# Waits before the transpose of the row maxima in the drain of the cross-attention pipeline (TensorE stream, PSUM bank 1)

A Trainium2 kernel in raw Bass, reviewed for correctness before it was run.

## The reference

~~~python
import numpy as np
import jax
import jax.numpy as jnp
def _softmax(x, axis=-1):
    return jax.nn.softmax(x, axis=axis)
def _gelu(x):
    return jax.nn.gelu(x, approximate=True)
def _silu(x):
    return jax.nn.silu(x)
def _sigmoid(x):
    return jax.nn.sigmoid(x)
def _layernorm(x, axis=-1, eps=1e-05):
    m = jnp.mean(x, axis=axis, keepdims=True)
    v = jnp.var(x, axis=axis, keepdims=True)
    return (x - m) / jnp.sqrt(v + eps)
def _scatter_add(tgt, idx, src, axis=0):
    return tgt.at[idx].add(src)
def _segment_sum(src, seg, n):
    return jax.ops.segment_sum(src, seg, n)
kernel_name = 'mk_xattn_ffn_d1_seqx_r8_6b2e9e'
def setup_inputs(seed: int=0):
    np.random.seed(seed)
    _w = jnp.asarray
    def _rec_inputs():
        import jax
        import jax.numpy as jnp
        _rk = jax.random.key(seed)
        x = 7.22e-05 + 1 * jax.random.normal(jax.random.fold_in(_rk, 1), (32, 128, 128), jnp.float32)
        _lenS = 128 - jax.random.randint(jax.random.fold_in(_rk, 7), (32,), 0, max(1, 128 // 4) + 1, jnp.int32)
        _lenS2 = 128 - jax.random.randint(jax.random.fold_in(_rk, 8), (32,), 0, max(1, 128 // 4) + 1, jnp.int32)
        _ctx_1024P = jax.random.normal(jax.random.fold_in(_rk, 11), (32, 16, 128), jnp.float32)
        _ctx_1024c = jax.random.dirichlet(jax.random.fold_in(_rk, 511), 0.3 * jnp.ones((16,), jnp.float32), (32, 128))
        _ctx_1024t = jnp.einsum('bsk,bkd->bsd', _ctx_1024c, _ctx_1024P)
        _ctx_1024t = _ctx_1024t * jax.lax.rsqrt(jnp.mean(jnp.square(_ctx_1024t)) + 1e-12) * 0.953939
        ctx_1024 = 4.13588e-05 + 0.999923 * (_ctx_1024t + 0.3 * jax.random.normal(jax.random.fold_in(_rk, 611), (32, 128, 128), jnp.float32))
        return (x, ctx_1024)
    x, ctx_1024 = _rec_inputs()
    def _L0_xattn_setup():
        import jax, jax.numpy as jnp
        import numpy as np
        D_MODEL = 128
        NUM_HEADS = 16
        HEAD_DIM = D_MODEL // NUM_HEADS
        MAX_SEQ = 64
        def rope_tables(seq_len, dim):
            inv_freq = 1.0 / 10000.0 ** (jnp.arange(0, dim, 2, dtype=jnp.float32) / dim)
            t = jnp.arange(seq_len, dtype=jnp.float32)
            freqs = jnp.einsum('i,j->ij', t, inv_freq)
            emb = jnp.concatenate([freqs, freqs], axis=-1)
            return (jnp.cos(emb), jnp.sin(emb))
        def rotate_half(x):
            x1, x2 = jnp.split(x, 2, axis=-1)
            return jnp.concatenate([-x2, x1], axis=-1)
        key = jax.random.key(seed)
        ks = jax.random.split(key, 12)
        B, S, D = (16, 64, D_MODEL)
        s = 1.0 / np.sqrt(D)
        inp = {'query': jax.random.normal(ks[0], (B, S, D), jnp.float32), 'key': jax.random.normal(ks[1], (B, S, D), jnp.float32), 'value': jax.random.normal(ks[2], (B, S, D), jnp.float32), 'Wq': jax.random.normal(ks[3], (D, D), jnp.float32) * s, 'bq': jnp.zeros((D,), jnp.float32), 'Wk': jax.random.normal(ks[4], (D, D), jnp.float32) * s, 'bk': jnp.zeros((D,), jnp.float32), 'Wv': jax.random.normal(ks[5], (D, D), jnp.float32) * s, 'bv': jnp.zeros((D,), jnp.float32), 'Wo': jax.random.normal(ks[6], (D, D), jnp.float32) * s, 'bo': jnp.zeros((D,), jnp.float32)}
        return inp
    _L0_xattn_all = _L0_xattn_setup()
    _L0_xattn_in = {k: v for k, v in _L0_xattn_all.items() if k in ('Wq', 'bq', 'Wk', 'bk', 'Wv', 'bv', 'Wo', 'bo')}
    del _L0_xattn_all
    def _L0_ffn_setup():
        import jax, jax.numpy as jnp
        import numpy as np
        DIM = 128
        DEPTH = 2
        HEADS = 8
        DIM_HEAD = 64
        WINDOW = 64
        INNER = HEADS * DIM_HEAD
        HID = int(DIM * 4 * 2 / 3)
        B, N = (2, 1024)
        QK_SCALE = 8.0
        def shift_token(t):
            t1, t2 = jnp.split(t, 2, axis=-1)
            t2 = jnp.pad(t2, ((0, 0), (1, 0), (0, 0)))[:, :-1]
            return jnp.concatenate([t1, t2], axis=-1)
        def l2norm(t):
            return t / jnp.clip(jnp.linalg.norm(t, axis=-1, keepdims=True), 1e-12)
        def rotate_half(x):
            x1, x2 = jnp.split(x, 2, axis=-1)
            return jnp.concatenate([-x2, x1], axis=-1)
        def rotary_xpos(q, k):
            n = q.shape[-2]
            half_idx = jnp.arange(0, DIM_HEAD, 2, dtype=jnp.float32)
            inv_freq = 1.0 / 10000.0 ** (half_idx / DIM_HEAD)
            t = jnp.arange(n, dtype=jnp.float32)
            freqs = t[:, None] * inv_freq[None, :]
            freqs = jnp.concatenate([freqs, freqs], axis=-1)
            base = (half_idx + 0.4 * DIM_HEAD) / (1.4 * DIM_HEAD)
            power = (t - n // 2) / float(WINDOW // 2)
            scale = base[None, :] ** power[:, None]
            scale = jnp.concatenate([scale, scale], axis=-1)
            cos, sin = (jnp.cos(freqs), jnp.sin(freqs))
            q = q * cos * scale + rotate_half(q) * sin * scale
            k = k * cos / scale + rotate_half(k) * sin / scale
            return (q, k)
        def local_attention(q, k, v):
            b, h, n, d = q.shape
            w = n // WINDOW
            bq = q.reshape(b, h, w, WINDOW, d) * QK_SCALE
            bk = k.reshape(b, h, w, WINDOW, d)
            bv = v.reshape(b, h, w, WINDOW, d)
            def look_around(t):
                p = jnp.pad(t, ((0, 0), (0, 0), (1, 0), (0, 0), (0, 0)))
                return jnp.concatenate([p[:, :, :w], p[:, :, 1:]], axis=3)
            bk, bv = (look_around(bk), look_around(bv))
            bt = jnp.arange(n).reshape(w, WINDOW)
            btp = jnp.pad(bt, ((1, 0), (0, 0)), constant_values=-1)
            btk = jnp.concatenate([btp[:w], btp[1:]], axis=1)
            sim = jnp.einsum('bhwid,bhwjd->bhwij', bq, bk)
            i = bt[:, :, None]
            j = btk[:, None, :]
            mask = (i < j) | (i > j + WINDOW) | (j == -1)
            sim = jnp.where(mask, -jnp.finfo(sim.dtype).max, sim)
            attn = jax.nn.softmax(sim, axis=-1)
            out = jnp.einsum('bhwij,bhwjd->bhwid', attn, bv)
            return out.reshape(b, h, n, d)
        def _layer(x, wqkv, qs, ksc, wo, lg, lb, w1, b1, w2, b2):
            b, n, _ = x.shape
            h = shift_token(x)
            qkv = h @ wqkv
            q, k, v = jnp.split(qkv, 3, axis=-1)
            to_heads = lambda t: t.reshape(b, n, HEADS, DIM_HEAD).transpose(0, 2, 1, 3)
            q, k, v = (to_heads(q), to_heads(k), to_heads(v))
            q = l2norm(q) * qs
            k = l2norm(k) * ksc
            q, k = rotary_xpos(q, k)
            o = local_attention(q, k, v)
            o = o.transpose(0, 2, 1, 3).reshape(b, n, INNER)
            x = x + o @ wo
            h = shift_token(x)
            mu = h.mean(-1, keepdims=True)
            var = h.var(-1, keepdims=True)
            h = (h - mu) / jnp.sqrt(var + 1e-05) * lg + lb
            h = h @ w1 + b1
            a, g = jnp.split(h, 2, axis=-1)
            h = a * jax.nn.gelu(g, approximate=False)
            x = x + h @ w2 + b2
            return x
        key = jax.random.key(seed)
        ks = jax.random.split(key, 6)
        return {'x': jax.random.normal(ks[0], (B, N, DIM), jnp.float32), 'wqkv': jax.random.normal(ks[1], (DEPTH, DIM, 3 * INNER), jnp.float32) * 0.02, 'q_scale': jnp.ones((DEPTH, DIM_HEAD), jnp.float32), 'k_scale': jnp.ones((DEPTH, DIM_HEAD), jnp.float32), 'wo': jax.random.normal(ks[2], (DEPTH, INNER, DIM), jnp.float32) * 0.02, 'ln_g': jnp.ones((DEPTH, DIM), jnp.float32), 'ln_b': jnp.zeros((DEPTH, DIM), jnp.float32), 'w1': jax.random.normal(ks[3], (DEPTH, DIM, 2 * HID), jnp.float32) * 0.02, 'b1': jnp.zeros((DEPTH, 2 * HID), jnp.float32), 'w2': jax.random.normal(ks[4], (DEPTH, HID, DIM), jnp.float32) * 0.02, 'b2': jnp.zeros((DEPTH, DIM), jnp.float32)}
    _L0_ffn_all = _L0_ffn_setup()
    _L0_ffn_in = {k: v for k, v in _L0_ffn_all.items() if k in ('wqkv', 'q_scale', 'k_scale', 'wo', 'ln_g', 'ln_b', 'w1', 'b1', 'w2', 'b2')}
    del _L0_ffn_all
    return {'x': x, 'ctx_1024': ctx_1024, 'L0_xattn_Wq': _L0_xattn_in['Wq'], 'L0_xattn_bq': _L0_xattn_in['bq'], 'L0_xattn_Wk': _L0_xattn_in['Wk'], 'L0_xattn_bk': _L0_xattn_in['bk'], 'L0_xattn_Wv': _L0_xattn_in['Wv'], 'L0_xattn_bv': _L0_xattn_in['bv'], 'L0_xattn_Wo': _L0_xattn_in['Wo'], 'L0_xattn_bo': _L0_xattn_in['bo'], 'L0_ffn_wqkv': _L0_ffn_in['wqkv'], 'L0_ffn_q_scale': _L0_ffn_in['q_scale'], 'L0_ffn_k_scale': _L0_ffn_in['k_scale'], 'L0_ffn_wo': _L0_ffn_in['wo'], 'L0_ffn_ln_g': _L0_ffn_in['ln_g'], 'L0_ffn_ln_b': _L0_ffn_in['ln_b'], 'L0_ffn_w1': _L0_ffn_in['w1'], 'L0_ffn_b1': _L0_ffn_in['b1'], 'L0_ffn_w2': _L0_ffn_in['w2'], 'L0_ffn_b2': _L0_ffn_in['b2']}
def reference(x, ctx_1024, L0_xattn_Wq, L0_xattn_bq, L0_xattn_Wk, L0_xattn_bk, L0_xattn_Wv, L0_xattn_bv, L0_xattn_Wo, L0_xattn_bo, L0_ffn_wqkv, L0_ffn_q_scale, L0_ffn_k_scale, L0_ffn_wo, L0_ffn_ln_g, L0_ffn_ln_b, L0_ffn_w1, L0_ffn_b1, L0_ffn_w2, L0_ffn_b2):
    import jax
    import jax.numpy as jnp
    def _L0_xattn_ref(query, key, value, Wq, bq, Wk, bk, Wv, bv, Wo, bo):
        import jax, jax.numpy as jnp
        import numpy as np
        D_MODEL = 128
        NUM_HEADS = 16
        HEAD_DIM = D_MODEL // NUM_HEADS
        MAX_SEQ = 64
        def rope_tables(seq_len, dim):
            inv_freq = 1.0 / 10000.0 ** (jnp.arange(0, dim, 2, dtype=jnp.float32) / dim)
            t = jnp.arange(seq_len, dtype=jnp.float32)
            freqs = jnp.einsum('i,j->ij', t, inv_freq)
            emb = jnp.concatenate([freqs, freqs], axis=-1)
            return (jnp.cos(emb), jnp.sin(emb))
        def rotate_half(x):
            x1, x2 = jnp.split(x, 2, axis=-1)
            return jnp.concatenate([-x2, x1], axis=-1)
        B, S, D = query.shape
        H, Hd = (NUM_HEADS, HEAD_DIM)
        scale = Hd ** (-0.5)
        def proj(x, W, b):
            y = jnp.einsum('bsd,ed->bse', x, W) + b
            return y.reshape(B, S, H, Hd).transpose(0, 2, 1, 3)
        q = proj(query, Wq, bq)
        k = proj(key, Wk, bk)
        v = proj(value, Wv, bv)
        cos, sin = rope_tables(S, Hd)
        cos = cos[None, None]
        sin = sin[None, None]
        q = q * cos + rotate_half(q) * sin
        k = k * cos + rotate_half(k) * sin
        attn = jnp.einsum('bhqd,bhkd->bhqk', q, k) * scale
        attn_w = jax.nn.softmax(attn, axis=-1)
        out = jnp.einsum('bhqk,bhkd->bhqd', attn_w, v)
        out = out.transpose(0, 2, 1, 3).reshape(B, S, D)
        out = jnp.einsum('bsd,ed->bse', out, Wo) + bo
        return out
    def _L0_ffn_ref(x, wqkv, q_scale, k_scale, wo, ln_g, ln_b, w1, b1, w2, b2):
        import jax, jax.numpy as jnp
        import numpy as np
        DIM = 128
        DEPTH = 2
        HEADS = 8
        DIM_HEAD = 64
        WINDOW = 64
        INNER = HEADS * DIM_HEAD
        HID = int(DIM * 4 * 2 / 3)
        B, N = (2, 1024)
        QK_SCALE = 8.0
        def shift_token(t):
            t1, t2 = jnp.split(t, 2, axis=-1)
            t2 = jnp.pad(t2, ((0, 0), (1, 0), (0, 0)))[:, :-1]
            return jnp.concatenate([t1, t2], axis=-1)
        def l2norm(t):
            return t / jnp.clip(jnp.linalg.norm(t, axis=-1, keepdims=True), 1e-12)
        def rotate_half(x):
            x1, x2 = jnp.split(x, 2, axis=-1)
            return jnp.concatenate([-x2, x1], axis=-1)
        def rotary_xpos(q, k):
            n = q.shape[-2]
            half_idx = jnp.arange(0, DIM_HEAD, 2, dtype=jnp.float32)
            inv_freq = 1.0 / 10000.0 ** (half_idx / DIM_HEAD)
            t = jnp.arange(n, dtype=jnp.float32)
            freqs = t[:, None] * inv_freq[None, :]
            freqs = jnp.concatenate([freqs, freqs], axis=-1)
            base = (half_idx + 0.4 * DIM_HEAD) / (1.4 * DIM_HEAD)
            power = (t - n // 2) / float(WINDOW // 2)
            scale = base[None, :] ** power[:, None]
            scale = jnp.concatenate([scale, scale], axis=-1)
            cos, sin = (jnp.cos(freqs), jnp.sin(freqs))
            q = q * cos * scale + rotate_half(q) * sin * scale
            k = k * cos / scale + rotate_half(k) * sin / scale
            return (q, k)
        def local_attention(q, k, v):
            b, h, n, d = q.shape
            w = n // WINDOW
            bq = q.reshape(b, h, w, WINDOW, d) * QK_SCALE
            bk = k.reshape(b, h, w, WINDOW, d)
            bv = v.reshape(b, h, w, WINDOW, d)
            def look_around(t):
                p = jnp.pad(t, ((0, 0), (0, 0), (1, 0), (0, 0), (0, 0)))
                return jnp.concatenate([p[:, :, :w], p[:, :, 1:]], axis=3)
            bk, bv = (look_around(bk), look_around(bv))
            bt = jnp.arange(n).reshape(w, WINDOW)
            btp = jnp.pad(bt, ((1, 0), (0, 0)), constant_values=-1)
            btk = jnp.concatenate([btp[:w], btp[1:]], axis=1)
            sim = jnp.einsum('bhwid,bhwjd->bhwij', bq, bk)
            i = bt[:, :, None]
            j = btk[:, None, :]
            mask = (i < j) | (i > j + WINDOW) | (j == -1)
            sim = jnp.where(mask, -jnp.finfo(sim.dtype).max, sim)
            attn = jax.nn.softmax(sim, axis=-1)
            out = jnp.einsum('bhwij,bhwjd->bhwid', attn, bv)
            return out.reshape(b, h, n, d)
        def _layer(x, wqkv, qs, ksc, wo, lg, lb, w1, b1, w2, b2):
            b, n, _ = x.shape
            h = shift_token(x)
            qkv = h @ wqkv
            q, k, v = jnp.split(qkv, 3, axis=-1)
            to_heads = lambda t: t.reshape(b, n, HEADS, DIM_HEAD).transpose(0, 2, 1, 3)
            q, k, v = (to_heads(q), to_heads(k), to_heads(v))
            q = l2norm(q) * qs
            k = l2norm(k) * ksc
            q, k = rotary_xpos(q, k)
            o = local_attention(q, k, v)
            o = o.transpose(0, 2, 1, 3).reshape(b, n, INNER)
            x = x + o @ wo
            h = shift_token(x)
            mu = h.mean(-1, keepdims=True)
            var = h.var(-1, keepdims=True)
            h = (h - mu) / jnp.sqrt(var + 1e-05) * lg + lb
            h = h @ w1 + b1
            a, g = jnp.split(h, 2, axis=-1)
            h = a * jax.nn.gelu(g, approximate=False)
            x = x + h @ w2 + b2
            return x
        for l in range(DEPTH):
            x = _layer(x, wqkv[l], q_scale[l], k_scale[l], wo[l], ln_g[l], ln_b[l], w1[l], b1[l], w2[l], b2[l])
        return x
    x = x + _L0_xattn_ref(_layernorm(x, axis=-1), ctx_1024, ctx_1024, L0_xattn_Wq, L0_xattn_bq, L0_xattn_Wk, L0_xattn_bk, L0_xattn_Wv, L0_xattn_bv, L0_xattn_Wo, L0_xattn_bo)
    x = x + _L0_ffn_ref(_layernorm(x, axis=-1), L0_ffn_wqkv, L0_ffn_q_scale, L0_ffn_k_scale, L0_ffn_wo, L0_ffn_ln_g, L0_ffn_ln_b, L0_ffn_w1, L0_ffn_b1, L0_ffn_w2, L0_ffn_b2)
    return x
_drawn_inputs = setup_inputs
def setup_inputs(seed=0):
    import zlib
    import numpy as np
    out = dict(_drawn_inputs(seed))
    spreads = {'L0_xattn_bq': (0.0, 0.409),
     'L0_xattn_bk': (0.0, 0.8),
     'L0_xattn_bv': (0.0, 0.1),
     'L0_xattn_bo': (0.0, 0.1),
     'L0_ffn_q_scale': (1.0, 0.6),
     'L0_ffn_k_scale': (1.0, 0.6),
     'L0_ffn_ln_g': (1.0, 0.6),
     'L0_ffn_ln_b': (0.0, 0.8),
     'L0_ffn_b1': (0.0, 0.8),
     'L0_ffn_b2': (0.0, 0.671)}
    factors = {'L0_ffn_w1': 6.608, 'L0_ffn_w2': 6.542}
    for name, (base, spread) in spreads.items():
        noise = np.random.default_rng([zlib.crc32(name.encode()), seed]).standard_normal(out[name].shape)
        drawn = base * np.exp(spread * noise) if base else spread * noise
        out[name] = jnp.asarray(drawn.astype(out[name].dtype))
    for name, factor in factors.items():
        out[name] = (out[name] * factor).astype(out[name].dtype)
    return out
~~~

## The kernel before

This version deadlocked:

~~~text
DeadlockException: Deadlock detected!
simulate(): machine quiescent with 11 timeline(s) still parked — deadlock:
  core 0 I-1162: parked on DeviceAcquire { device: Engine { engine: PE, component: WAIT_STAGE }, role: OTHER, parts: DeviceParts { mask: 65535, mode: 0 } }
  core 0 I-1162: parked on SemWait { wait: SyncWait { sync_type: semaphore, id: 125, ant_name: Some("x_bias"), wait_mode: sem_ge_imm, wait_value: Some(37), wait_reg: None }, receive_overhead_ns: 29 }
  core 0 I-1164: parked on DeviceAcquire { device: Engine { engine: PE, component: WAIT_STAGE }, role: OTHER, parts: DeviceParts { mask: 65535, mode: 0 } }
  core 0 I-1166: parked on DeviceAcquire { device: Engine { engine: PE, component: WAIT_STAGE }, role: OTHER, parts: DeviceParts { mask: 65535, mode: 0 } }
  core 0 I-134: parked on SemWait { wait: SyncWait { sync_type: semaphore, id: 158, ant_name: Some("l_qk"), wait_mode: sem_ge_reg, wait_value: None, wait_reg: Some("SP_tmp_131") }, receive_overhead_ns: 0 }
  core 0 I-2445: parked on SemWait { wait: SyncWait { sync_type: semaphore, id: 139, ant_name: Some("x_topt"), wait_mode: sem_ge_imm, wait_value: Some(35), wait_reg: None }, receive_overhead_ns: 4 }
  core 0 I-3522: parked on SemWait { wait: SyncWait { sync_type: semaphore, id: 148, ant_name: Some("x_wo"), wait_mode: sem_ge_imm, wait_value: Some(34), wait_reg: None }, receive_overhead_ns: 11 }
[cut]
~~~

Parts that the change does not touch are left out, as marked.

~~~python
from contextlib import ExitStack
import concourse.bass as bass
from concourse import mybir
fp32 = mybir.dt.float32
bf16 = mybir.dt.bfloat16
ALU = mybir.AluOpType
ACT = mybir.ActivationFunctionType
AX = mybir.AxisListType
LEAD = 4
class Signal:
    def __init__(self, sem, per):
        self.sem, self.per = sem, per
def after(signal, g, k=None):
    return (g + LEAD) * signal.per + (signal.per if k is None else k)
def pipeline(eng, step, count, lags):
    head = lags + lags % 2
    for t in range(head):
        step(t, t % 2, lambda lag, t=t: lag <= t)
    with eng.Fori(head // 2, count // 2) as pair:
        step(2 * pair, 0, lambda lag: True)
        step(2 * pair + 1, 1, lambda lag: True)
    for t in range(count, count + lags):
        step(t, t % 2, lambda lag, t=t: t - lag < count)
def build(nc, ins, out):
    x, ctx_in = ins["x"], ins["ctx_1024"]
    NS, T, D = x.shape
    HX, DX = 16, 8
    HL, DL = 8, 64
    LAYERS = ins["L0_ffn_wqkv"].shape[0]
    INNER = HL * DL
    HID = ins["L0_ffn_w2"].shape[1]
    NJ = (HID + 127) // 128
    REST = HID - 128 * (NJ - 1)
    CH = 4
    EPS = 1e-5
    SCALE_X = float(DX) ** -0.5
    SCALE_L = 8.0
    NG, GW, SLOTS = HX // 2, 2 * DX, 6
    KG = SLOTS * GW
    HIGH, MID, LOW = (slice(0, 3), slice(2, 5)), (slice(3, 6, 2), slice(0, 6, 5)), (4, 1)
    X_STAT, X_PROJ, X_ROT, X_SCORE, X_WEIGH, X_OUT, X_Y = range(7)
    L_PROJ, L_ROT, L_SCORE, L_WEIGH = range(4)
    F_STAT, F_NORM, F_UP, F_DOWN = range(4)
    with ExitStack() as ctx:
        def sb(name, shape, dt=fp32):
            return ctx.enter_context(nc.sbuf_tensor(name, shape, dt))
        def signal(name, per=1):
            return Signal(ctx.enter_context(nc.semaphore(name)), per)
# ... lines 49 to 92 left out
        parts = sb("parts", [128, 2, 2, NG, SLOTS, GW], bf16)
        rest = sb("rest", [128, 2 * D])
        qx = sb("qx", [KG, 2, NG, 128], bf16)
        kx = sb("kx", [KG, 2, NG, 2, 128], bf16)
        topp = sb("topp", [128, 3, HX], bf16)
        topr = sb("topr", [128, HX])
        topT = sb("topT", [3 * HX, 128], bf16)
        vx = sb("vx", [128, 2, HX, DX + 1])
        vl = sb("vl", [128, 2, HL, DL + 1])
        top = sb("top", [128, 2, HX])
        prob = sb("prob", [128, 2, HL, 128])
        probT = sb("probT", [128, HX, 128])
        rsum = sb("rsum", [128, HX])
        o_sb = sb("o_sb", [128, INNER])
        oT = sb("oT", [128, INNER])
        yb = sb("yb", [128, 2, D])
        gate = sb("gate", [128, 2, NJ, 128])
        hid = sb("hid", [128, 2, NJ, 128])
        ps = ctx.enter_context(nc.psum_tensor("ps", [128, 8, 512], fp32))
        S = lambda n: ctx.enter_context(nc.semaphore(n))
        shift_zero, const_in, wx_loaded, setup_v, setup_t, setup_e = S("shift_zero"), S("const_in"), S("wx_loaded"), S("setup_v"), S("setup_t"), S("setup_e")
        x_in = [S("x_in0"), S("x_in1")]
        ctx_in_sem = [S("ctx_in0"), S("ctx_in1")]
        wl_in, wf_in, tab_ready, out_add, out_done = S("wl_in"), S("wf_in"), S("tab_ready"), S("out_add"), S("out_done")
        settled = S("settled")
        x_stat, x_mv, x_ve, x_rstd, x_norm = (signal(n) for n in ("x_stat", "x_mv", "x_ve", "x_rstd", "x_norm"))
        x_tr, x_trc, x_proj, x_vproj = (signal(n) for n in ("x_tr", "x_trc", "x_proj", "x_vproj"))
        x_bias, x_v = signal("x_bias"), signal("x_v")
        x_t, x_rot, x_bo = signal("x_t", 3), signal("x_rot"), signal("x_bo")
        x_hi, x_rest, x_mid, x_lo = signal("x_hi", 2), signal("x_rest"), signal("x_mid", 2), signal("x_lo", 2)
        x_qkt, x_qkc = signal("x_qkt", 4), signal("x_qkc", 4)
        x_s, x_max = signal("x_s", HX // CH), signal("x_max", HX // CH)
        x_topp, x_topt, x_toptc = signal("x_topp", 4), signal("x_topt"), signal("x_toptc")
        x_st, x_exp, x_pv = (signal(n, HX // CH) for n in ("x_st", "x_exp", "x_pv"))
        x_rsum, x_o, x_ot, x_otc, x_wo, x_res = (signal(n) for n in ("x_rsum", "x_o", "x_ot", "x_otc", "x_wo", "x_res"))
        x_stat2, x_mv2, x_ve2, x_rstd2 = (signal(n) for n in ("x_stat2", "x_mv2", "x_ve2", "x_rstd2"))
        y_in = signal("y_in")
        l_yb, l_ht, l_htc = signal("l_yb"), signal("l_ht"), signal("l_htc", 2)
        l_qk, l_vp = signal("l_qk"), signal("l_vp")
        l_raw, l_sq, l_v, l_ss, l_ssc, l_rn = (signal(n) for n in ("l_raw", "l_sq", "l_v", "l_ss", "l_ssc", "l_rn"))
        l_t2, l_t1, l_add, l_rot = signal("l_t2", 2), signal("l_t1"), signal("l_add"), signal("l_rot")
        l_qkt, l_qktc = signal("l_qkt"), signal("l_qktc")
        l_s, l_max, l_sub, l_exp, l_pt, l_ptc, l_pv, l_rsum, l_o = (
            signal(n, HL // CH) for n in ("l_s", "l_max", "l_sub", "l_exp", "l_pt", "l_ptc", "l_pv", "l_rsum", "l_o"))
        l_ot, l_otc, l_wo = signal("l_ot"), signal("l_otc"), signal("l_wo")
        y_attn = signal("y_attn")
        f_yb, f_sh, f_stat, f_mv, f_ve, f_rstd = (signal(n) for n in ("f_yb", "f_sh", "f_stat", "f_mv", "f_ve", "f_rstd"))
        f_norm, f_t, f_tc, f_w1 = signal("f_norm", 2), signal("f_t"), signal("f_tc"), signal("f_w1", 2)
        f_gate, f_hid, f_w2 = signal("f_gate", NJ), signal("f_hid", NJ), signal("f_w2")
        def begin(eng, *signals):
            for s in signals:
                eng.sem_inc(s.sem, LEAD * s.per)
        def rows(j):
            return 128 if j < NJ - 1 else REST
        def bc(ap, shape):
            return ap.to_broadcast(shape)
        def settle(eng):
            eng.sem_inc(settled, 1)
        block = ctx.enter_context(nc.Block())
        consts = [(ident[:, :], ins["c_ident"]), (shiftm[:, :], ins["c_shift"]),
                  (sq[:, 0:128], ins["c_band"]), (ropex[:, :, :], ins["c_ropex"]), (ropel[:, :, :], ins["c_ropel"]),
                  (gmask[:, :], ins["c_gmask"]), (selin[:, :], ins["c_sel"])]
        N_CONST = len(consts) + 4
        N_WL, N_WF_IN = 2 + 6, 4 + 2 * NJ + 2
        N_SETUP = 8
        @block.sync
        def _(eng):
            for i, name in enumerate(("Wq", "Wk", "Wv", "Wo")):
                eng.dma_start(wx_in[:, i, :], ins["L0_xattn_" + name]).then_inc(wx_loaded, 16)
            for dst, src in consts:
                eng.dma_start(dst, src).then_inc(const_in, 16)
            for i, name in enumerate(("bq", "bk", "bv")):
                eng.dma_start(biasx[:, i * D:(i + 1) * D],
                              ins["L0_xattn_" + name].partition_broadcast(128)).then_inc(const_in, 16)
            eng.dma_start(box[:, :], ins["L0_xattn_bo"].partition_broadcast(128)).then_inc(const_in, 16)
            def load(t, p):
                eng.dma_start(x_all[:, bass.ds(t, 1), :], x[bass.ds(t, 1), :, :].rearrange("s t d -> t s d"))\
                   .then_inc(x_in[p], 16)
                eng.dma_start(ctxb[:, p:p + 1, :], ctx_in[bass.ds(t, 1), :, :].rearrange("s t d -> t s d"))\
                   .then_inc(ctx_in_sem[p], 16)
            load(0, 0)
            load(1, 1)
            with eng.Fori(1, NS // 2) as pair:
                for p in range(2):
                    t = 2 * pair + p
                    eng.wait_ge(x_in[p], 16 * pair)
                    settle(eng)
                    eng.wait_ge(ctx_in_sem[p], 16 * pair)
                    settle(eng)
                    eng.wait_ge(x_tr.sem, after(x_tr, t - 2))
                    settle(eng)
                    load(t, p)
            with eng.Fori(0, LAYERS) as layer:
                def of(name):
                    return ins["L0_ffn_" + name][bass.ds(layer, 1)]
                eng.wait_ge(l_qk.sem, after(l_qk, layer * NS - 1))
                settle(eng)
                eng.wait_ge(l_vp.sem, after(l_vp, layer * NS - 1))
                settle(eng)
                eng.wait_ge(l_wo.sem, after(l_wo, layer * NS - 1))
                settle(eng)
                eng.wait_ge(l_t1.sem, after(l_t1, layer * NS - 1))
                settle(eng)
                eng.dma_start(wqkv[:, :], of("wqkv").rearrange("a d n -> d (a n)")).then_inc(wl_in, 16)
                eng.dma_start(wol[:, :, :], of("wo").rearrange("a (c p) n -> p (a c) n", p=128)).then_inc(wl_in, 16)
                H2 = DL // 2
                for i, name in ((0, "q_scale"), (2, "k_scale")):
                    row = of(name).rearrange("a d -> (a d)")
                    eng.dma_start(scales[:, i, :], row.partition_broadcast(128)).then_inc(wl_in, 16)
                    eng.dma_start(scales[:, i + 1, 0:H2], row[H2:DL].partition_broadcast(128)).then_inc(wl_in, 16)
                    eng.dma_start(scales[:, i + 1, H2:DL], row[0:H2].partition_broadcast(128)).then_inc(wl_in, 16)
                eng.wait_ge(f_w1.sem, after(f_w1, layer * NS - 1))
                settle(eng)
                eng.wait_ge(f_w2.sem, after(f_w2, layer * NS - 1))
                settle(eng)
                eng.wait_ge(f_hid.sem, after(f_hid, layer * NS - 1))
                settle(eng)
                eng.wait_ge(f_tc.sem, after(f_tc, layer * NS - 1))
                settle(eng)
                eng.dma_start(w1[:, :], of("w1").rearrange("a d n -> d (a n)")).then_inc(wf_in, 16)
                w2row = of("w2").rearrange("a k n -> (a k) n")
                eng.dma_start(w2[:, 0:NJ - 1, :], w2row[0:128 * (NJ - 1), :].rearrange("(j p) n -> p j n", p=128))\
                   .then_inc(wf_in, 16)
                eng.dma_start(w2[0:REST, NJ - 1, :], w2row[128 * (NJ - 1):HID, :]).then_inc(wf_in, 16)
                eng.dma_start(w2[REST:REST + 1, NJ - 1, :], of("b2")).then_inc(wf_in, 16)
                b1row = of("b1").rearrange("a n -> (a n)")
                for half in range(2):
                    for j in range(NJ):
                        lo = half * HID + 128 * j
                        eng.dma_start(b1[0:rows(j), half, j:j + 1],
                                      b1row[lo:lo + rows(j)].rearrange("(n a) -> n a", a=1)).then_inc(wf_in, 16)
                for i, name in enumerate(("ln_g", "ln_b")):
                    eng.dma_start(lgb[:, i:i + 1], of(name).rearrange("a d -> d a")).then_inc(wf_in, 16)
            OUT_CHUNKS = 4
            n = NS // OUT_CHUNKS
            for c in range(OUT_CHUNKS):
                eng.wait_ge(out_add, c + 1)
                eng.dma_start(out[c * n:(c + 1) * n, :, :].rearrange("s t d -> t s d"),
                              x_all[:, c * n:(c + 1) * n, :]).then_inc(out_done, 16)
            eng.wait_ge(out_done, 16 * OUT_CHUNKS)
        @block.tensor
        def _(eng):
            begin(eng, x_tr, x_proj, x_vproj, x_qkt, x_s, x_topt, x_st, x_pv, x_ot, x_wo,
                  l_ht, l_qk, l_vp, l_qkt, l_s, l_pt, l_pv, l_ot, l_wo, f_sh, f_t, f_w1, f_w2)
            eng.wait_ge(wx_loaded, 64)
            eng.wait_ge(const_in, 16 * N_CONST)
            for i in range(4):
                mm = eng.transpose(ps[:, 0, i * 128:(i + 1) * 128], wx_in[:, i, :], ident[:, :])
            mm.then_inc(setup_t, 1)
            eng.wait_ge(setup_e, 1)
            eng.wait_ge(setup_v, N_SETUP)
            def step_x(t, p, active):
                def project_in():
                    g, b = t - X_PROJ, (p - X_PROJ) % 2
                    eng.wait_ge(x_norm.sem, after(x_norm, g))
                    eng.wait_ge(ctx_in_sem[b], 8 * (g - b + 2))
                    eng.wait_ge(x_trc.sem, after(x_trc, g - 1))
                    eng.wait_ge(x_v.sem, after(x_v, g - 2))
                    eng.wait_ge(x_bias.sem, after(x_bias, g - 1))
                    eng.transpose(ps[:, 1, 0:128], xn[:, b, :], ident[:, :])
                    eng.transpose(ps[:, 1, 128:256], ctxb[:, b, :], ident[:, :]).then_inc(x_tr.sem, 1)
                def project_qk():
                    g, b = t - X_PROJ, (p - X_PROJ) % 2
                    eng.wait_ge(x_trc.sem, after(x_trc, g))
                    eng.matmul(ps[:, 1, 256:384], hT[:, b, 0, :], wx[:, 0, :], start=True, stop=True)
                    eng.matmul(ps[:, 1, 384:512], hT[:, b, 1, :], wx[:, 1, :], start=True, stop=True)\
                       .then_inc(x_proj.sem, 1)
                def project_v():
                    g, b = t - X_ROT, (p - X_ROT) % 2
                    eng.wait_ge(x_v.sem, after(x_v, g - 1))
                    eng.wait_ge(x_bias.sem, after(x_bias, g))
                    if active(X_PROJ):
                        eng.wait_ge(x_trc.sem, after(x_trc, g + 1))
                    eng.matmul(ps[:, 1, 0:128], hT[:, b, 1, :], wx[:, 2, :], start=True, stop=True)\
                       .then_inc(x_vproj.sem, 1)
                def parts_T(i):
                    g, b = t - X_SCORE, (p - X_SCORE) % 2
                    eng.wait_ge(x_lo.sem, after(x_lo, g))
                    eng.wait_ge(x_qkc.sem, after(x_qkc, g - 1, i + 3))
                    for n in range(4):
                        mm = eng.matmul(ps[0:KG, 2 + i % 2, n * 128:(n + 1) * 128],
                                        parts[:, b, i // 2, (i % 2) * 4 + n, :, :].rearrange("p s d -> p (s d)"),
                                        identb[:, :], start=True, stop=True)
                    mm.then_inc(x_qkt.sem, 1)
                def scores(c):
                    g, b = t - X_SCORE, (p - X_SCORE) % 2
                    eng.wait_ge(x_qkc.sem, after(x_qkc, g, 3 + c // 2))
                    eng.wait_ge(x_max.sem, after(x_max, g - 1, c + 3))
                    for n in range(2):
                        mm = eng.matmul(ps[:, 4 + c % 2, n * 256:(n + 1) * 256], qx[:, b, 2 * c + n, :],
                                        kx[:, b, 2 * c + n, :, :].rearrange("p a b -> p (a b)"), start=True, stop=True)
                    mm.then_inc(x_s.sem, 1)
                def maxima_T():
                    g = t - X_WEIGH
                    eng.wait_ge(x_topp.sem, after(x_topp, g))
                    eng.wait_ge(x_v.sem, after(x_v, g + 1))
                    eng.wait_ge(x_bias.sem, after(x_bias, g + 2))
                    eng.matmul(ps[0:3 * HX, 1, 256:384], topp[:, :, :].rearrange("p s h -> p (s h)"), identb[:, :],
                               start=True, stop=True).then_inc(x_topt.sem, 1)
                def scores_T(c):
                    g, b = t - X_WEIGH, (p - X_WEIGH) % 2
                    if c == 0:
                        eng.wait_ge(x_toptc.sem, after(x_toptc, g))
                    eng.wait_ge(x_exp.sem, after(x_exp, g - 1, c + 3))
                    for h in range(c * CH, (c + 1) * CH):
                        dst = ps[:, 6 * (1 - c % 2), (h % CH) * 128:(h % CH + 1) * 128]
                        eng.matmul(dst, sel[:, h, :], topT[:, :], start=True, stop=False)
                        mm = eng.matmul(dst, kx[:, b, h // 2, h % 2, :], qx[:, b, h // 2, :], start=False, stop=True)
                    mm.then_inc(x_st.sem, 1)
                def weigh(c):
                    g, b = t - X_WEIGH, (p - X_WEIGH) % 2
                    eng.wait_ge(x_exp.sem, after(x_exp, g, c + 1))
                    if c == 0:
                        eng.wait_ge(x_v.sem, after(x_v, g))
                        eng.wait_ge(x_res.sem, after(x_res, g - 1))
                    for h in range(c * CH, (c + 1) * CH):
                        mm = eng.matmul(ps[:, 7, h * (DX + 1):(h + 1) * (DX + 1)], probT[:, h, :],
                                        vx[:, b, h, :], start=True, stop=True)
                    mm.then_inc(x_pv.sem, 1)
                def o_T():
                    g = t - X_OUT
                    eng.wait_ge(x_o.sem, after(x_o, g))
                    eng.transpose(ps[:, 7, 256:384], o_sb[:, 0:128], ident[:, :]).then_inc(x_ot.sem, 1)
                def project_out():
                    g = t - X_OUT
                    eng.wait_ge(x_otc.sem, after(x_otc, g))
                    eng.matmul(ps[:, 7, 384:512], oT[:, 0:128], wx[:, 3, :], start=True, stop=True)\
                       .then_inc(x_wo.sem, 1)
                if active(X_SCORE):
                    parts_T(0)
                    parts_T(1)
                if active(X_OUT):
                    o_T()
                if active(X_PROJ):
                    project_in()
                if active(X_WEIGH):
                    maxima_T()
                if active(X_OUT):
                    project_out()
                if active(X_SCORE):
                    parts_T(2)
                if active(X_WEIGH):
                    scores_T(0)
                if active(X_SCORE):
                    parts_T(3)
                if active(X_WEIGH):
                    scores_T(1)
                    weigh(0)
                if active(X_SCORE):
                    scores(0)
                if active(X_WEIGH):
                    scores_T(2)
                    weigh(1)
                if active(X_SCORE):
                    scores(1)
                if active(X_ROT):
                    project_v()
                if active(X_PROJ):
                    project_qk()
                if active(X_WEIGH):
                    scores_T(3)
                    weigh(2)
                if active(X_SCORE):
                    scores(2)
                if active(X_WEIGH):
                    weigh(3)
                if active(X_SCORE):
                    scores(3)
            pipeline(eng, step_x, NS, X_Y)
            with eng.Fori(0, LAYERS) as layer:
                base = layer * NS
                def step_l(t, p, active):
                    def tokens_T():
                        g, b = base + t - L_PROJ, (p - L_PROJ) % 2
                        eng.wait_ge(l_yb.sem, after(l_yb, g))
                        eng.wait_ge(l_htc.sem, after(l_htc, g - 1))
                        eng.transpose(ps[:, 0, 0:128], yb[:, b, :], ident[:, :]).then_inc(l_ht.sem, 1)
                    def project_qk():
                        g, b = base + t - L_PROJ, (p - L_PROJ) % 2
                        eng.wait_ge(l_htc.sem, after(l_htc, g))
                        eng.wait_ge(l_sq.sem, after(l_sq, g - 1))
                        for c in range(2):
                            mm = eng.matmul(ps[:, 1 + c, :], hT[:, b, 0, :], wqkv[:, c * INNER:(c + 1) * INNER],
                                            start=True, stop=True)
                        mm.then_inc(l_qk.sem, 1)
                    def project_v():
                        g, b = base + t - L_ROT, (p - L_ROT) % 2
                        eng.wait_ge(l_htc.sem, after(l_htc, g))
                        eng.wait_ge(l_v.sem, after(l_v, g - 1))
                        eng.matmul(ps[:, 3, :], hT[:, b, 0, :], wqkv[:, 2 * INNER:3 * INNER],
                                   start=True, stop=True).then_inc(l_vp.sem, 1)
                    def qk_T():
                        g, b = base + t - L_SCORE, (p - L_SCORE) % 2
                        eng.wait_ge(l_rot.sem, after(l_rot, g))
                        eng.wait_ge(l_sub.sem, after(l_sub, g - 1))
                        for i in range(2 * INNER // 128):
                            mm = eng.transpose(ps[:, 4 + i // 4, (i % 4) * 128:(i % 4 + 1) * 128],
                                               rot[:, b, i * 128:(i + 1) * 128], ident[:, :])
                        mm.then_inc(l_qkt.sem, 1)
                    def scores():
                        g, b = base + t - L_SCORE, (p - L_SCORE) % 2
                        eng.wait_ge(l_qktc.sem, after(l_qktc, g))
                        for c in range(2):
                            eng.matmul(ps[:, 4 + c, :], identb[:, :], bandm[:, :], start=True, stop=True)
                        for h in range(HL):
                            r, c, s = DL * (h % 2), h % 2, h // 2
                            q = qkT[r:r + DL, b, s * 128:(s + 1) * 128]
                            k = qkT[r:r + DL, b, INNER + s * 128:INNER + (s + 1) * 128]
                            mm = eng.matmul(ps[:, 4 + c, s * 128:(s + 1) * 128], q, k,
                                            start=False, stop=True, skip_group_check=True)
                            if s == CH - 1:
                                mm.then_inc(l_s.sem, 1)
                    def prob_T(c):
                        g, b = base + t - L_WEIGH, (p - L_WEIGH) % 2
                        eng.wait_ge(l_exp.sem, after(l_exp, g, c + 1))
                        if c == 0:
                            eng.wait_ge(l_otc.sem, after(l_otc, g - 1))
                        else:
                            eng.wait_ge(y_attn.sem, after(y_attn, g - 1))
                        for h in range(c * CH, (c + 1) * CH):
                            mm = eng.transpose(ps[:, 6 + c, (h % CH) * 128:(h % CH + 1) * 128],
                                               prob[:, b, h, :], ident[:, :])
                        mm.then_inc(l_pt.sem, 1)
                    def weigh(c):
                        g, b = base + t - L_WEIGH, (p - L_WEIGH) % 2
                        eng.wait_ge(l_ptc.sem, after(l_ptc, g, c + 1))
                        if c == 0:
                            eng.wait_ge(l_v.sem, after(l_v, g))
                        for s in range(CH):
                            mm = eng.matmul(ps[:, 6 + c, s * (DL + 1):(s + 1) * (DL + 1)],
                                            probT[:, c * CH + s, :], vl[:, b, 2 * s + c, :], start=True, stop=True)
                        mm.then_inc(l_pv.sem, 1)
                    def o_T():
                        g = base + t - L_WEIGH
                        eng.wait_ge(l_o.sem, after(l_o, g))
                        for i in range(INNER // 128):
                            mm = eng.transpose(ps[:, 6, i * 128:(i + 1) * 128],
                                               o_sb[:, i * 128:(i + 1) * 128], ident[:, :])
                        mm.then_inc(l_ot.sem, 1)
                    def project_out():
                        g = base + t - L_WEIGH
                        eng.wait_ge(l_otc.sem, after(l_otc, g))
                        NB = INNER // 128
                        for i in range(NB):
                            mm = eng.matmul(ps[:, 7, 0:128], oT[:, i * 128:(i + 1) * 128], wol[:, i, :],
                                            start=(i == 0), stop=(i == NB - 1))
                        mm.then_inc(l_wo.sem, 1)
                    if active(L_SCORE):
                        qk_T()
                    if active(L_WEIGH):
                        prob_T(0)
                        prob_T(1)
                    if active(L_PROJ):
                        tokens_T()
                    if active(L_SCORE):
                        scores()
                    if active(L_WEIGH):
                        weigh(0)
                        weigh(1)
                    if active(L_PROJ):
                        project_qk()
                    if active(L_WEIGH):
                        o_T()
                    if active(L_ROT):
                        project_v()
                    if active(L_WEIGH):
                        project_out()
                eng.wait_ge(wl_in, (layer + 1) * (16 * N_WL))
                eng.wait_ge(setup_v, N_SETUP)
                pipeline(eng, step_l, NS, L_WEIGH)
                def step_f(t, p, active):
                    def shift():
                        g, b = base + t - F_STAT, (p - F_STAT) % 2
                        eng.wait_ge(f_yb.sem, after(f_yb, g))
                        eng.wait_ge(f_norm.sem, after(f_norm, g - 2))
                        eng.matmul(ps[:, 5 * b, 0:D // 2], shiftm[:, :], yb[:, b, D // 2:D], start=True, stop=True)\
                           .then_inc(f_sh.sem, 1)
                    def tokens_T():
                        g, b = base + t - F_NORM, (p - F_NORM) % 2
                        eng.wait_ge(f_norm.sem, after(f_norm, g))
                        eng.wait_ge(f_tc.sem, after(f_tc, g - 1))
                        eng.transpose(ps[:, 1, 0:128], xn[:, b, :], ident[:, :]).then_inc(f_t.sem, 1)
                    def expand():
                        g, b = base + t - F_UP, (p - F_UP) % 2
                        eng.wait_ge(f_tc.sem, after(f_tc, g))
                        eng.wait_ge(f_hid.sem, after(f_hid, g - 2))
                        for half, bank in ((1, 3 + 4 * b), (0, 2 + 4 * b)):
                            for j in range(NJ):
                                lo = half * HID + 128 * j
                                mm = eng.matmul(ps[0:rows(j), bank, j * 128:(j + 1) * 128],
                                                w1[:, lo:lo + rows(j)], hT[:, b, 0, :], start=True, stop=True)
                            mm.then_inc(f_w1.sem, 1)
# ... lines 485 to 504 left out
        def _(eng):
# ... lines 506 to 509 left out
            def step_x(t, p, active):
# ... lines 511 to 517 left out
                def high_parts(i):
                    g, b = t - X_ROT, (p - X_ROT) % 2
                    eng.wait_ge(x_rot.sem, after(x_rot, g))
                    eng.wait_ge(x_qkt.sem, after(x_qkt, g - 2))
# ... lines 522 to 524 left out
                def parts_T(i):
                    g, b = t - X_SCORE, (p - X_SCORE) % 2
                    eng.wait_ge(x_qkt.sem, after(x_qkt, g, i + 1))
                    eng.wait_ge(x_st.sem, after(x_st, g - 2))
# ... lines 529 to 547 left out
                def o_T():
# ... lines 549 to 551 left out
                    eng.activation(oT[:, 0:128], ps[:, 7, 256:384], ACT.Copy).then_inc(x_otc.sem, 1)
                if active(X_SCORE):
                    parts_T(0)
                    parts_T(1)
# ... lines 556 to 559 left out
                if active(X_PROJ):
                    tokens_T()
                if active(X_SCORE):
                    parts_T(2)
                if active(X_WEIGH):
                    exps(0)
                if active(X_SCORE):
                    parts_T(3)
                if active(X_WEIGH):
                    exps(1)
                if active(X_ROT):
                    high_parts(0)
                    high_parts(1)
# ... lines 573 to 576 left out
            with eng.Fori(0, LAYERS) as layer:
                base = layer * NS
                def step_l(t, p, active):
                    def tokens_T():
# ... lines 581 to 583 left out
                        H = D // 2
# ... lines 585 to 667 left out
        def _(eng):
            begin(eng, x_stat, x_mv, x_ve, x_norm, x_bias, x_v, x_rot, x_rest, x_mid, x_lo, x_max, x_rsum, x_o, x_res,
                  x_stat2, x_mv2, x_ve2, y_in, l_ss, l_t1, l_add, l_rot, l_max, l_sub, l_rsum, l_o, y_attn,
                  f_stat, f_mv, f_ve, f_norm, f_hid)
# ... lines 672 to 682 left out
            def step_x(t, p, active):
# ... lines 684 to 703 left out
                def bias_qk():
# ... lines 705 to 707 left out
                    eng.tensor_tensor(raw[:, 0, 0, 0:256], ps[:, 1, 256:512], biasx[:, 0:256], ALU.add)\
                       .then_inc(x_bias.sem, 1)
                def bias_v():
                    g, b = t - X_ROT, (p - X_ROT) % 2
                    eng.wait_ge(x_vproj.sem, after(x_vproj, g))
                    eng.wait_ge(x_pv.sem, after(x_pv, g - 2))
                    eng.tensor_tensor(vx[:, b, :, 0:DX], ps[:, 1, 0:128].rearrange("p (h d) -> p h d", d=DX),
                                      biasx[:, 256:384].rearrange("p (h d) -> p h d", d=DX), ALU.add)\
                       .then_inc(x_v.sem, 1)
                def rotate():
                    g, b = t - X_ROT, (p - X_ROT) % 2
                    eng.wait_ge(x_t.sem, after(x_t, g))
                    eng.wait_ge(x_rest.sem, after(x_rest, g - 2))
                    eng.tensor_tensor(rot[:, b, 0:256], t1[:, b, 0, 0:256], t2[:, b, 0, 0:256], ALU.add)\
                       .then_inc(x_rot.sem, 1)
                def remainder():
                    g, b = t - X_ROT, (p - X_ROT) % 2
                    eng.wait_ge(x_hi.sem, after(x_hi, g))
                    eng.wait_ge(x_lo.sem, after(x_lo, g - 1))
# ... lines 727 to 729 left out
                def middle_parts(i):
                    g, b = t - X_ROT, (p - X_ROT) % 2
                    eng.wait_ge(x_rest.sem, after(x_rest, g))
                    eng.tensor_copy(parts[:, b, i, :, MID[i], :],
                                    bc(rest[:, i * D:(i + 1) * D].rearrange("p (g d) -> p g d", d=GW).unsqueeze(2),
                                       [128, NG, 2, GW])).then_inc(x_mid.sem, 1)
                def low_parts(i):
                    g, b = t - X_ROT, (p - X_ROT) % 2
                    eng.wait_ge(x_mid.sem, after(x_mid, g, i + 1))
                    eng.tensor_tensor(parts[:, b, i, :, LOW[i], :],
                                      rest[:, i * D:(i + 1) * D].rearrange("p (g d) -> p g d", d=GW),
                                      parts[:, b, i, :, 5, :], ALU.subtract).then_inc(x_lo.sem, 1)
                def maxima(c):
                    g, b = t - X_SCORE, (p - X_SCORE) % 2
                    eng.wait_ge(x_s.sem, after(x_s, g, c + 1))
                    if c == 0:
# ... lines 746 to 798 left out
                if active(X_Y):
                    stats2(2)
                if active(X_ROT):
                    rotate()
                if active(X_OUT):
                    residual()
                if active(X_Y):
                    normalise_y()
                if active(X_SCORE):
                    maxima(0)
                if active(X_ROT):
                    remainder()
                    middle_parts(0)
                    middle_parts(1)
                if active(X_SCORE):
                    maxima(1)
                if active(X_ROT):
                    low_parts(0)
                    low_parts(1)
                if active(X_PROJ):
                    bias_qk()
                if active(X_ROT):
                    bias_v()
                if active(X_SCORE):
                    maxima(2)
                    maxima(3)
# ... lines 825 to 829 left out
            with eng.Fori(0, LAYERS) as layer:
# ... lines 831 to 922 left out
                def step_f(t, p, active):
                    H = D // 2
# ... lines 925 to 985 left out
        def _(eng):
# ... lines 987 to 989 left out
            def step_x(t, p, active):
# ... lines 991 to 995 left out
                def rotary():
                    g, b = t - X_ROT, (p - X_ROT) % 2
                    eng.wait_ge(x_bias.sem, after(x_bias, g))
                    eng.wait_ge(x_rot.sem, after(x_rot, g - 2))
                    r = raw[:, 0, 0, 0:256].rearrange("p (h d) -> p h d", d=DX)
# ... lines 1001 to 1021 left out
                def add_bo():
                    g = t - X_ROT
                    xi = x_all[:, bass.ds(g, 1), :]
                    eng.wait_ge(x_norm.sem, after(x_norm, g))
# ... lines 1026 to 1035 left out
                if active(X_Y):
                    inv_std2()
                if active(X_ROT):
                    rotary()
                    add_bo()
# ... lines 1041 to 1093 left out
_INS = ["x", "ctx_1024", "L0_xattn_Wq", "L0_xattn_bq", "L0_xattn_Wk", "L0_xattn_bk", "L0_xattn_Wv", "L0_xattn_bv",
# ... lines 1095 to 1124 left out
def kernel(**inputs):
# ... lines 1126 to 1131 left out
    ins = {name: nc.dram_tensor(name + "_dram", a.shape, mybir.dt.from_np(a.dtype), kind="ExternalInput").ap()
           for name, a in arrays.items()}
    out = nc.dram_tensor("out_dram", inputs["x"].shape, fp32, kind="ExternalOutput").ap()
# ... lines 1135 to 1138 left out
~~~

## The change

The cross-attention phase is a seven-stage software pipeline over 32 sequences. PSUM bank 1 is shared by the token transposes, the q/k/v projections and the transposed split maxima. `maxima_T` must wait until VectorE has evacuated the bank, so it waits for the v bias of sequence `g + 1` and the q/k bias of sequence `g + 2`. In the drain those sequences no longer exist, so each wait is now issued only while the sequence it waits for exists.

~~~diff
--- before.py
+++ after.py
@@ -284,10 +284,12 @@
                     mm.then_inc(x_s.sem, 1)
                 def maxima_T():
                     g = t - X_WEIGH
                     eng.wait_ge(x_topp.sem, after(x_topp, g))
-                    eng.wait_ge(x_v.sem, after(x_v, g + 1))
-                    eng.wait_ge(x_bias.sem, after(x_bias, g + 2))
+                    if active(X_SCORE):
+                        eng.wait_ge(x_v.sem, after(x_v, g + 1))
+                    if active(X_ROT):
+                        eng.wait_ge(x_bias.sem, after(x_bias, g + 2))
                     eng.matmul(ps[0:3 * HX, 1, 256:384], topp[:, :, :].rearrange("p s h -> p (s h)"), identb[:, :],
                                start=True, stop=True).then_inc(x_topt.sem, 1)
                 def scores_T(c):
                     g, b = t - X_WEIGH, (p - X_WEIGH) % 2
~~~

## The check

The check is the build for the chip, then a run in the instruction-level simulator with its race detector on. The run must end, and the outputs must be finite and agree with the reference within bounds. The ways it can end:

A. it passes
B. a data race: two accesses to the same memory (SBUF, PSUM or DRAM) that nothing orders, a PSUM bank conflict among them
C. a semaphore race: a wait that different increments can meet, or an increment or clear that is not ordered with a wait and can change what the wait sees
D. deadlock or hang: instructions wait on each other for ever, whether the build finds the cycle, the simulator stops, or the run times out
E. NaN or inf turns up in an output or on the way
F. wrong values: finite, but they differ from the reference by more than the check allows
G. a read of memory that was never written or still holds another tile's data, or an access out of bounds
H. the build refuses the kernel: no space, an operand or instruction that the hardware rules do not allow, or a check of the builder such as low-precision accumulation
I. the chip stops the program with an error

## The review, before the run

**Counts in the drain.** `pipeline(eng, step_x, NS, X_Y)` unrolls t = 0..5, loops over t = 6..31 and drains t = 32..37. A `per` = 1 signal ends at LEAD + 32 = 36. `maxima_T` has g = t - 4, so the bias wait asks for t + 3 and the v wait for t + 2.
- t = 33: bias asks 36 and v asks 35. Both can be met.
- t = 34: bias would ask 37, the parked value in the message. `active(X_ROT)` is 32 < 32, so it is skipped. v asks 36 under `active(X_SCORE)` (31 < 32), which `bias_v` of sequence 31 supplies.
- t = 35: v would ask 37. `active(X_SCORE)` is false, so it is skipped.
- t = 36: X_WEIGH is inactive.

In the head, X_WEIGH first runs at t = 4, when both guards are true. In the loop the predicate is always true. The guards match the supply exactly at both ends.

**Does a skipped wait leave bank 1 open?** The Trainium skill's PSUM page says two engines on one bank and quadrant collide even at different columns, so every reader of bank 1 matters.
- `bias_qk` of sequence 31 is waited for at t = 33 by both `maxima_T` and `project_v`. Later PE writes follow in program order.
- `bias_v` of sequence 31 is waited for at t = 34. The write at t = 35 follows it.
- The last ScalarE token copy is covered by `after(x_trc, g + 1)` in `project_v` at t = 32, where X_PROJ is still active.
- The copy of the transposed maxima is covered by `after(x_toptc, g)` in `scores_T(0)`. That precedes `project_v` in the same step and `maxima_T` in the next.

**Steady state in bank 1.** `project_in` raises `x_tr`, and `maxima_T` then writes the same bank. This is safe if ScalarE copies the maxima before `tokens_T`. That call is in hidden lines just before `tokens_T`, and the exps and copies around it fit that order. `project_v` followed by `project_qk` is safe because VectorE runs `bias_qk`, which needs `x_proj`, before `bias_v`. The earlier run got through t = 33 and stopped only at the 37.

**A new cycle?** `bias_v` of sequence 31 waits for `x_pv` of sequence 29, which PE finishes at t = 33. PE needs `x_v` of 31 only at t = 34. `x_topp` of 30 needs the maxima from step 33. The parked ScalarE `x_topt` ≥ 35 and `x_wo` ≥ 34 both sit downstream of the blocked matmul. They clear when it issues.

**Other drain waits on PE.** `parts_T`, `scores`, `scores_T`, `weigh`, `o_T` and `project_out` refer to g or earlier. The forward wait on `x_trc` in `project_v` already has its guard.

**Hand-over to the layers.**
- Bank 0: `weigh(3)` waits for all exps of 31.
- Bank 1: closed above.
- Banks 2 and 3: `scores(2)` and `scores(3)` need all four `x_qkc`.
- Banks 4 and 5: the maxima of 31 precede `x_topp` of 31.
- Bank 7: the residual of 31 precedes VectorE's layer work that raises `l_rot`, which `qk_T` waits for.

The visible layer code waits on the last reader of banks 4 to 7 (`l_sub`, `l_ptc`, `l_o`, `l_otc`, `y_attn`).

**Written bits.** `maxima_T` uses `start=True` in bank 1, where no accumulation group stays open. The skill's PSUM page says such a matmul clears bits and not data, so unread transposes survive.

**Numerics.** q slots are h,h,h,m,l,m and k slots are m,l,h,h,h,m. That gives the six leading products, and slot 5 is the middle part for both. The change touches no arithmetic.

**Least trusted.** The rest of the drain and the two layers did not run in the earlier version, as it stopped at t = 34. Much of the ScalarE, VectorE and GpSimd code is hidden. An unguarded forward wait there, or a bound missed in the final comparison, could still show.

A 0.78, B 0.07, C 0.02, D 0.05, E 0.01, F 0.04, G 0.01, H 0.01, I 0.01

Forecast: A.

## The result

The version passed the check.

## Why

The change concerns two waits of `maxima_T` on TensorE. What decides is whether each wait is skipped exactly where no increment can come, and whether a skip leaves PSUM bank 1 open.

**Counts.** `x_bias` and `x_v` have `per` = 1; each starts at LEAD = 4 and gains 32, so it ends at 36. The step `t` has `g = t - X_WEIGH = t - 4`. `after(x_bias, g + 2)` therefore asks for t + 3, and `after(x_v, g + 1)` asks for t + 2.

| t | x_bias asks | X_ROT active | x_v asks | X_SCORE active |
|---|---|---|---|---|
| 33 | 36 | yes | 35 | yes |
| 34 | 37 | no, skipped | 36 | yes |
| 35 | 38 | no, skipped | 37 | no, skipped |

Each guard switches off at the first value above 36.

**The earlier run decides the cause.** Its message has I-1162 parked on `x_bias` with `wait_value: Some(37)`, which by the count is `maxima_T` at t = 34. In TensorE's code order that wait stands before the matmul that increments `x_topt` and before `project_out`, which increments `x_wo`. The parked waits for `x_topt` at 35 (g = 30) and `x_wo` at 34 (g = 29) both ask for increments that TensorE would make at t = 34. They wait for TensorE, and TensorE waits for an increment of a sequence 32 that does not exist. This is a count that is never reached, not a ring of engines. With the guards in place the run ended.

**Bank 1 when the waits are skipped.**
- `bias_qk` of sequence 31 is waited for at t = 33, by `maxima_T` and again in `project_v` through `eng.wait_ge(x_bias.sem, after(x_bias, g))`.
- `bias_v` of sequence 31 is waited for at t = 34, through the guarded `x_v` wait, which asks 36.
- Later TensorE writes to the bank follow these waits in TensorE's own order. No newer projection enters the bank in the drain.
- The reader of the transposed maxima is waited for by `eng.wait_ge(x_toptc.sem, after(x_toptc, g))` in `scores_T(0)`, before the next write to bank 1.

**Bank 1 in the steady state.** `project_in` raises `x_tr`, and `maxima_T` then writes the same bank with no wait on `x_trc` of that trip. This is safe if the engine that copies the tokens first copies the maxima, because it then cannot start the token copy before `x_topt`. The lines for the maxima copy are left out. The pass with the race detector on fits that order but does not print it.

**Small slips.**
- Guarding only the `x_bias` wait would move the hang one step. At t = 34 `x_v` asks 36 and passes; at t = 35 it asks 37 and never does. Not run.
- Guarding the `x_bias` wait with `active(X_PROJ)` would drop it at t = 33, the first trip on which `bias_qk` of sequence 31 is waited for. The order would then no longer be stated by name: it would rest on the `x_v` wait for 35, because VectorE's listed order puts `bias_qk` of sequence 31 before `bias_v` of sequence 30 in step t = 32, and on whatever `x_topp` carries. Not run.

**What the evidence does not settle.** In VectorE's listed order `maxima(3)` follows `bias_qk` and `bias_v` of the same step. If `x_topp` depends on that step's maxima, it may already carry the order that these two waits state. No run without the waits is shown, so whether they are needed is open.

## On a chip

No run on a chip is shown. The Trainium skill's PSUM page says that two engines in one bank and quadrant at once raise an error and can spoil data even at different columns, so bank 1, shared by TensorE, ScalarE and VectorE, depends on the same semaphore order holding under real timing. The simulator's pass supports that order but does not measure it there.

## The review in hindsight

The forecast was right. The deciding step was the drain count: "bias would ask 37, the parked value in the message", followed by the same count for `x_v` at t = 35, which showed that the two guards need different stages and have them. The second step that mattered was asking what still orders bank 1 once a wait is skipped, and naming the last real wait for sequence 31 on each signal.

At least two statements went further than the printed code. "That call is in hidden lines just before `tokens_T`" states a placement that is only an inference from the gap in the listing. "The parked ScalarE `x_topt` ≥ 35 and `x_wo` ≥ 34" names an engine that neither the message nor a printed line gives. Neither changed the result; the second did not, since both waits sit behind `maxima_T` in TensorE's order whichever engine issues them.

## What to carry to other kernels

In an unrolled drain of a software pipeline, work out the final value of each semaphore and compare it with every wait that looks ahead of its own item; once g + k no longer exists, a wait for it that asks for more than that value is never met. Give each such wait its own guard, one that tests whether item g + k itself exists (here the lag `X_WEIGH` - k, which is not the lag of the stage that raises the signal), because two waits in one function can run out on different trips. Then check that the last real item is still waited for before its buffer or bank is written again. A parked value one above the final count points to a missing producer rather than to a ring of engines.
